# A change to a kernel

A Trainium2 kernel in raw Bass. Each change is traced through the code before it is run; then its result is given, and at the end why.

## The inputs

From the reference program:

~~~python
kernel_name = 'mk_decoder_postln_d1_seqx_r4_4b5d56'
~~~

The reference program's inputs, by name, type and shape:

~~~text
x: float32 [4, 1024, 256]
ctx_1024: float32 [4, 154, 256]
L0_attn_W_attn: float32 [256, 768]
L0_attn_b_attn: float32 [768]
L0_attn_W_proj: float32 [256, 256]
L0_attn_b_proj: float32 [256]
L0_attn_omega: float32 [16, 128]
L0_xattn_W_attn: float32 [256, 768]
L0_xattn_b_attn: float32 [768]
L0_xattn_W_proj: float32 [256, 256]
L0_xattn_b_proj: float32 [256]
L0_ffn_router_weight: float32 [16, 256]
L0_ffn_e_bias: float32 [16]
L0_ffn_gate_w: float32 [16, 128, 256]
L0_ffn_up_w: float32 [16, 128, 256]
L0_ffn_down_w: float32 [16, 256, 128]
L0_ffn_sh_gate_w: float32 [256, 256]
L0_ffn_sh_up_w: float32 [256, 256]
L0_ffn_sh_down_w: float32 [256, 256]
~~~

## The kernel

This version passes the check below. Parts that the changes do not touch are left out, as marked.

~~~python
from contextlib import ExitStack
import concourse.bass as bass
from concourse import mybir
F32 = mybir.dt.float32
BF16 = mybir.dt.bfloat16
F32R = mybir.dt.float32r
I32 = mybir.dt.int32
U32 = mybir.dt.uint32
ALU = mybir.AluOpType
ACT = mybir.ActivationFunctionType
AX = mybir.AxisListType
B, T, C = 4, 1024, 256
# ... lines 13 to 15 left out
EXPERTS, SHARED, INNER = 16, 2, 128
ALL_EXPERTS = EXPERTS + SHARED
# ... lines 18 to 20 left out
P = 128
TILE = 512
HALVES = T // TILE
CT = C // P
TB = TILE // P
# ... lines 26 to 40 left out
class Phase:
# ... lines 42 to 59 left out
    def sb(self, name, shape, dt=F32):
        return self.ctx.enter_context(self.nc.sbuf_tensor(f"{self.name}_{name}", shape, dt, side=self.side))
    def ps(self, name, shape, dt=F32):
        return self.ctx.enter_context(self.nc.psum_tensor(f"{self.name}_{name}", shape, dt))
# ... lines 64 to 141 left out
class CloseInputs:
# ... lines 143 to 148 left out
    def place(self, ph):
# ... lines 150 to 159 left out
        else:
            self.router = ph.sb("router", [P, CT, 32])
    def load_consts(self, eng, io):
# ... lines 163 to 170 left out
        else:
            eng.dma_start(self.router[:, :, :], io["router"].rearrange("(a p) e -> p a e", p=P)).then_inc(self.consts_in, 16)
# ... lines 173 to 191 left out
def project(nc, io, whole, linear):
    xT, w_d, bT_d, bv_d, v_out = io["xT1"], io["w1"], io["bT1"], io["bv1"], io["v"]
# ... lines 194 to 196 left out
    with Phase(nc, "pj") as ph:
# ... lines 198 to 214 left out
        ps_qk = ph.ps("ps_qk", [P, 2, TILE])
        ps_v = ph.ps("ps_v", [P, TB, C])
# ... lines 217 to 220 left out
        turn = ph.sem("turn")
# ... lines 222 to 232 left out
        ps_n = ph.ps("ps_n", [32, TILE])
# ... lines 234 to 238 left out
        def load_x(eng, b, half):
            eng.dma_start(x[:, half], xT[bass.ds(b * C, C), half * TILE:(half + 1) * TILE]
# ... lines 241 to 309 left out
        def _(act):
            act.wait_ge(consts_in, 16 * n_consts + START)
            nc.scalar.activation(w_hi[:, :, :], w[:, :, :], ACT.Copy).then_inc(w_hi_done, 1)
            def x_first(b, half):
# ... lines 314 to 316 left out
                nc.scalar.activation(x_hi[:, half], x[:, half], ACT.Copy).then_inc(x_hi_done, 1)
            def row(b, more):
                for half in range(HALVES):
# ... lines 320 to 328 left out
                    for s in range(NS):
# ... lines 330 to 334 left out
                        nc.scalar.activation(parts[:, half * NS + s, 0], full[:, s], ACT.Copy).then_inc(qk_first, 1)
# ... lines 336 to 345 left out
        def _(pool):
            def x_rest(b, half):
                pool.wait_ge(x_hi_done, b * HALVES + half + 1 + START)
                pool.sem_inc(turn, 1)
# ... lines 350 to 400 left out
def linear_attention(nc, io, given, closing):
    SLOTS = QUADS
    ROUNDS = NQ // SLOTS
    with Phase(nc, "la") as ph:
# ... lines 405 to 416 left out
        ps_kT, ps_qT, ps_k, ps_att = (ph.ps(n, [P, 4, P]) for n in ("ps_kT", "ps_qT", "ps_k", "ps_att"))
        ps_y = ph.ps("ps_y", [P, TILE])
        ps_stateT = ph.ps("ps_stateT", [P, TILE])
        ps_state = ph.ps("ps_state", [P, TILE])
# ... lines 421 to 606 left out
def close_attention(nc, io, stage, closing, weights=None, softmax=None):
# ... lines 608 to 613 left out
    with Phase(nc, f"cl{stage}") as ph:
# ... lines 615 to 621 left out
        xT = ph.sb("xT", [P, HALVES, CT, TILE])
        stats, moments = ph.sb("stats", [P, TB, 6]), ph.sb("moments", [P, TB, 2])
        var, power, rstd = (ph.sb(n, [P, TB]) for n in ("var", "power", "rstd"))
        ps_o = ph.ps("ps_o", [P, AHEAD, TB, C])
        ps_t = ph.ps("ps_t", [P, CT, TILE])
# ... lines 627 to 630 left out
        turn = ph.sem("turn")
        normed, stored, stored_T = (ph.sems(n, HALVES) for n in ("normed", "stored", "stored_T"))
        t_ps, t_done = ph.sem("t_ps"), ph.sem("t_done")
        if on:
# ... lines 635 to 639 left out
            ps_qk = ph.ps("ps_qk", [P, 2, TILE])
            ps_v = ph.ps("ps_v", [P, TB, C])
# ... lines 642 to 646 left out
        else:
            router = closing.router
            scoreT = ph.sb("scoreT", [P, TILE])
            score = ph.sb("score", [P, HALVES, TB, EXPERTS])
            ps_r = ph.ps("ps_r", [32, TILE])
            ps_s = ph.ps("ps_s", [P, TB, P])
            cleared = ph.sem("cleared")
            r_ps, r_done, s_ps, s_done = (ph.sem(n) for n in ("r_ps", "r_done", "s_ps", "s_done"))
# ... lines 655 to 669 left out
        def _(sp):
# ... lines 671 to 675 left out
            def batch_row(b, more):
                for half in range(HALVES):
# ... lines 678 to 685 left out
                    if not on:
                        sp.wait_ge(t_done, tile(b, half) + 1 + START)
                        sp.dma_start(io["xT3"][bass.ds(b * C, C), cols].rearrange("(a p) t -> p a t", p=P),
                                     xT[:, half]).then_inc(stored_T[half], 16)
# ... lines 690 to 719 left out
        def _(pool):
# ... lines 721 to 729 left out
            def root(b, half):
                pool.wait_ge(var_ready, tile(b, half) + 1 + START)
                pool.sem_inc(turn, 1)
                nc.gpsimd.tensor_tensor(rstd[:, :], var[:, :], power[:, :], ALU.pow).then_inc(rooted, 1)
            inputs(0, 0)
            inputs(0, 1)
            if on:
                root(0, 0)
            for b in range(B - 1):
                root(b, AHEAD % 2)
                inputs(b + 1, 0)
                root(*((b + 1, 0) if on else (b, 1)))
                if not on:
                    if b < SHARED:
                        weights.remainder(pool, nc.gpsimd, b)
                inputs(b + 1, 1)
            for half in range(AHEAD % 2, HALVES):
                root(B - 1, half)
        @blk.tensor
        def _(pe):
            pe.wait_ge(consts_in, 16 * N_CONST + START)
            def out_project(b, half):
                pe.wait_ge(scaled, tile(b, half) + 1 + START)
                wait_summed(pe, tile(b, half), AHEAD)
                for t in range(TB):
                    for a in range(CT):
                        last = nc.tensor.matmul(ps_o[:, half % AHEAD, t], yn[:, half, a, t * P:(t + 1) * P], w[:, a],
                                                start=a == 0, stop=a == CT - 1)
                last.then_inc(o_ps, 1)
            def qkv(b, half):
                n = tile(b, half)
                pe.wait_ge(t_done, n + 1 + START)
                for s in range(NS):
                    pe.wait_ge(qk_full[s % 2], use(b, half, s) + START)
                    for a in range(CT):
                        last = nc.tensor.matmul(ps_qk[:, s % 2], w_qkv[:, a, s * P:(s + 1) * P], xT[:, half, a],
# ... lines 766 to 768 left out
                for t in range(TB):
                    for a in range(CT):
                        last = nc.tensor.matmul(ps_v[:, t], xT[:, half, a, t * P:(t + 1) * P], w_qkv[:, a, 2 * C:3 * C],
                                                start=a == 0, stop=a == CT - 1)
                last.then_inc(v_ps, 1)
            def route(b, half):
                n = tile(b, half)
                pe.wait_ge(t_done, n + 1 + START)
                pe.wait_ge(r_done, n + START)
                for a in range(CT):
                    last = nc.tensor.matmul(ps_r[:, :], router[:, a], xT[:, half, a], start=a == 0, stop=a == CT - 1)
                last.then_inc(r_ps, 1)
            def turn_scores(b, half):
# ... lines 782 to 784 left out
                for t in range(TB):
                    last = nc.tensor.transpose(ps_s[:, t], scoreT[:, t * P:(t + 1) * P], ident[:, :])
                last.then_inc(s_ps, 1)
            def row(b, first, more):
                for half in range(HALVES):
                    pe.wait_ge(normed[half], b + 1 + START)
                    pe.wait_ge(t_done, tile(b, half) + START)
                    for a in range(CT):
                        for t in range(TB):
                            last = nc.tensor.transpose(ps_t[:, a, t * P:(t + 1) * P], xn[:, half, t, a * P:(a + 1) * P], ident[:, :])
                    last.then_inc(t_ps, 1)
# ... lines 796 to 798 left out
                    if more or not row_ahead:
                        out_project(b + row_ahead, half_ahead)
# ... lines 801 to 804 left out
            for half in range(AHEAD):
                out_project(0, half)
# ... lines 807 to 813 left out
        def _(act):
# ... lines 815 to 821 left out
            def store_scores(b, half):
                n = tile(b, half)
                act.wait_ge(s_ps, n + 1 + START)
                act.wait_ge(scores_out[half], b * 16 + START)
                nc.scalar.activation(score[:, half], ps_s[:, :, 0:EXPERTS], ACT.Copy).then_inc(s_done, 1)
                act.wait_ge(s_done, n + 1 + START)
                act.dma_start(io["score"][bass.ds(b * T + half * TILE, TILE)].rearrange("(n p) e -> p n e", p=P),
                              score[:, half]).then_inc(scores_out[half], 16)
            def row(b, first, more):
                for half in range(HALVES):
# ... lines 832 to 834 left out
                    act.wait_ge(t_ps, n + 1 + START)
                    if not on:
                        act.wait_ge(stored_T[half], b * 16 + START)
                    nc.scalar.activation(xT[:, half], ps_t[:, :, :], ACT.Copy).then_inc(t_done, 1)
                    if not on:
# ... lines 840 to 842 left out
                        nc.scalar.activation(scoreT[0:32, :], ps_r[:, :], ACT.Sigmoid).then_inc(r_done, 1)
# ... lines 844 to 859 left out
        def _(dve):
# ... lines 861 to 870 left out
            def sum_up(b, half):
                n = tile(b, half)
                dve.wait_ge(o_ps, n + 1 + START)
                dve.wait_ge(biased, n + 1 + START)
                dve.wait_ge(normed[1 - half], b + half + START)
                for t in range(0, TB, 2):
                    ins = nc.vector.tensor_tensor(z[:, t:t + 2], ps_o[:, half % AHEAD, t:t + 2], xb[:, half, t:t + 2], ALU.add)
                ins.then_inc(summed, 1)
                dve.wait_ge(summed, n + 1 + START)
                layernorm_stats(nc, dve, chain, z, stats, moments, var).then_inc(var_ready, 1)
            def normalise(b, half):
                dve.wait_ge(rooted, tile(b, half) + 1 + START)
                dve.wait_ge(stored[half], b * 16 + START)
                for t in range(TB):
                    ins = nc.vector.tensor_scalar(xn[:, half, t], z[:, t], moments[:, t, 0:1], rstd[:, t:t + 1],
                                                  ALU.subtract, ALU.mult)
                ins.then_inc(normed[half], 1)
# ... lines 888 to 910 left out
            def row(b, more):
                chain.restart()
                for half in range(HALVES):
                    following = (b, 1) if half == 0 else (b + 1, 0) if more else None
                    if following:
                        sum_up(*following)
                    if on:
                        split(b, half, (0, 1))
                    if following:
                        normalise(*following)
# ... lines 921 to 923 left out
            sum_up(0, 0)
            normalise(0, 0)
# ... lines 926 to 953 left out
        bank = (m + (m >= START_PIECES)) % MAX_BANKS
# ... lines 955 to 959 left out
def pieces_between(lead):
# ... lines 961 to 965 left out
    through, at, done, total = [], 0, 0, sum(order)
    for n, cost in enumerate(steps):
        at += cost
        while done < PIECES and sum(order[:done + 1]) <= total * at / sum(steps):
# ... lines 970 to 979 left out
def softmax_attention(nc, io, given, closing, zeroed):
    SLOTS = QUADS
    with Phase(nc, "sa") as ph:
# ... lines 983 to 995 left out
        ps_s = ph.ps("ps_s", [P, 2, 2, TILE])
        ps_m = ph.ps("ps_m", [P, MAX_BANKS, BANK])
        ps_y = ph.ps("ps_y", [P, TILE])
# ... lines 999 to 1004 left out
        scored = ph.sem("scored")
        expd = ph.sems("expd", 2)
        masked, summed = ph.sem("masked"), ph.sem("summed")
        turn = ph.sem("turn")
# ... lines 1009 to 1015 left out
        def after(b, g, n=1):
# ... lines 1017 to 1066 left out
        def _(pe):
# ... lines 1068 to 1091 left out
            def scores(b, g, group, u):
# ... lines 1093 to 1096 left out
                if kind == "rest":
                    for j in range(4):
                        last = nc.tensor.matmul(ps_s[32 * j:32 * j + 32, s, 0], k[g][:, j, 0:MEMW - P], q[g][:, j, queries],
                                                start=True, stop=True)
                else:
                    for jj in range(2):
# ... lines 1103 to 1105 left out
                        last = nc.tensor.matmul(ps_s[:, s, jj, 0:TILE - first], keys, q[g][:, j, queries], start=True, stop=True)
                last.then_inc(scored, 1)
# ... lines 1108 to 1166 left out
        def _(act):
            def copy_half(b, g, half):
                act.wait_ge(summed, quad_before(b, g) * HALVES + half + 1 + START)
                act.wait_ge(stored[g % 2], b * (QUADS // 2 * 16) + g // 2 * 16 + START)
                nc.scalar.activation(y[:, g % 2, half * TILE:(half + 1) * TILE], ps_y[:, :], ACT.Copy).then_inc(y_done, 1)
            ph.begun(act)
            load_k(act, 0, 1)
            with act.Fori(0, B) as b:
                for g in range(QUADS):
                    for half, kind, kb, first, units in GROUPS_OF_QUAD:
                        for u in units:
                            s, slot = u % 2, prob_slot(g, u)
                            act.wait_ge(scored, quad_before(b, g) * UNITS + u + 1 + START)
                            if kind == "rest":
                                src, dst = ps_s[:, s, 0], prob[:, slot, 0]
                            else:
                                src, dst = ps_s[:, s, :, 0:TILE - first], prob[:, slot, :, 0:TILE - first]
# ... lines 1184 to 1190 left out
        def _(pool):
# ... lines 1192 to 1199 left out
            for b in range(B):
                for g in range(QUADS):
# ... lines 1202 to 1210 left out
                    for half, kind, kb, first, units in GROUPS_OF_QUAD:
                        if kind == "causal" and kb >= half * KEY_BLOCKS:
                            for u in units:
                                pool.wait_ge(expd[u % 2], quad_before(b, g) * (UNITS // 2) + u // 2 + 1 + START)
                                pool.sem_inc(turn, 1)
# ... lines 1216 to 1260 left out
                chain.link(nc.vector.tensor_tensor(max_rest[:, :], turned, to[:, 0], ALU.subtract))
                chain.link(nc.vector.tensor_copy(to[:, 1], max_rest[:, :]))
                nc.vector.tensor_tensor(to[:, 2], max_rest[:, :], to[:, 1], ALU.subtract).then_inc(max_split, 1)
            reduce_pieces(0, 0, 0, FIRST_PIECES)
            for b in range(B):
                chain.restart()
                for g in range(QUADS):
                    quad(b, g)
EXPERT_W = 2 * C + C
DOWN = 2 * C
NT = B * HALVES
ALLB = NT * TB
ROUTE_TILES = ((0, 1), (1, 2), (2, 4), (4, 6), (6, 7), (7, 8))
N_ROUTES = len(ROUTE_TILES)
MOST_BLOCKS = 2 * TB
NLIST = 144
PAIRS = NLIST // 2
FRESH = N_ROUTES * EXPERTS
SCATTERS = TB * TOPK
ZERO_RUN = NLIST * C // NQ
def pairs_for(tile):
    last = [hi for lo, hi in ROUTE_TILES if lo <= tile < hi][0]
    return min(PAIRS, -(-(last * TB * TOPK + EXPERTS - 1) // 2))
def group_at(tile):
    return {hi - 1: g for g, (lo, hi) in enumerate(ROUTE_TILES)}.get(tile)
def scattered_by(n):
    ready = max((hi for lo, hi in ROUTE_TILES if hi <= n + 1), default=0) * SCATTERS
    return min(ready, (n + 1) * SCATTERS - 3) if n < NT - 1 else NT * SCATTERS
class Places:
    def __init__(self, ph):
        self.weight = ph.sb("weight", [P, ALLB, TOPK])
        self.row = ph.sb("row", [P, ALLB, TOPK], I32)
        self.first = ph.sb("first", [1, NLIST], I32)
def close_and_place(nc, io, closing, table, places, zeroed):
# ... lines 1295 to 1304 stand in the diff
        e_bias, score = ph.sb("e_bias", [P, MOST_BLOCKS, EXPERTS]), ph.sb("score", [P, ALLB, EXPERTS])
        earlier_group = ph.sb("earlier_group", [P, GROUPS, GROUPS])
        expert = ph.sb("expert", [P, EXPERTS])
        until_f32 = ph.sb("until_f32", [P, P])
        until, every = ph.sb("until", [P, P], BF16), ph.sb("every", [P, P], BF16)
        minus_first, list_rows = ph.sb("minus_first", [FRESH, 1]), ph.sb("list_rows", [FRESH, NLIST])
        silu, h = ph.sb("silu", [P, 2, TILE]), ph.sb("h", [P, H_SLOTS, TILE])
        acc = ph.sb("acc", [P, 2, TB, C])
        biased, rank, carried = (ph.sb(n, [P, MOST_BLOCKS, EXPERTS]) for n in ("biased", "rank", "carried"))
        couples = ph.sb("couples", [P, MOST_BLOCKS, GROUPS, 6])
        gsum, place = (ph.sb(n, [P, MOST_BLOCKS, GROUPS]) for n in ("gsum", "place"))
        above, level = (ph.sb(n, [P, MOST_BLOCKS, GROUPS, GROUPS]) for n in ("above", "level"))
        largest, chosen = ph.sb("largest", [P, MOST_BLOCKS, 8]), ph.sb("chosen", [P, MOST_BLOCKS, 8], U32)
        chosen_f32 = ph.sb("chosen_f32", [P, MOST_BLOCKS, TOPK])
        match, found = (ph.sb(n, [P, MOST_BLOCKS, TOPK, EXPERTS]) for n in ("match", "found"))
        kept_b = ph.sb("kept_b", [P, MOST_BLOCKS + 1, EXPERTS], BF16)
        four, wsum = ph.sb("four", [P, MOST_BLOCKS, TOPK]), ph.sb("wsum", [P, MOST_BLOCKS])
        ones16 = ph.sb("ones16", [P, EXPERTS])
        counts, held, earlier = ([ph.sb(f"{n}{i}", [P, EXPERTS]) for i in range(2)] for n in ("counts", "held", "earlier"))
        whole = ph.sb("whole", [P, EXPERTS], I32)
        base, gap, none_new = (ph.sb(n, [P, EXPERTS]) for n in ("base", "gap", "none_new"))
        fresh, fresh_end = ph.sb("fresh", [P, N_ROUTES, EXPERTS]), ph.sb("fresh_end", [P, N_ROUTES, EXPERTS])
# ... lines 1327 to 1335 stand in the diff
        scaled, biased_x, o_ps, summed, var_ready, rooted = (
            ph.sem(n) for n in ("scaled", "biased_x", "o_ps", "summed", "var_ready", "rooted"))
        shifted, normed, t_ps, t_done, s_ps, scored = (ph.sem(n) for n in ("shifted", "normed", "t_ps", "t_done", "s_ps", "scored"))
        g_ps, u_ps, silu_done, multiplied, d_ps, added = (ph.sem(n) for n in ("g_ps", "u_ps", "silu_done", "multiplied", "d_ps", "added"))
        acc_out = ph.sems("acc_out", 2)
        kept_done, rank_ps, placed = ph.sem("kept_done"), ph.sem("rank_ps"), ph.sem("placed")
        scattered = ph.sem("scattered")
        fresh_done, fresh_ps, spans_done, first_ps = (ph.sem(n) for n in ("fresh_done", "fresh_ps", "spans_done", "first_ps"))
        blk = ph.block()
        @blk.sync
        def _(sp):
            sp.dma_start(den[:, :], den_rows(io, B - 1)).then_inc(den_in, 16)
            sp.wait_ge(den_inv, 1)
            sp.dma_start(inv_rows(io, B - 1), den[:, :]).then_inc(inv_out, 16)
            sp.dma_start(e_bias[:, :, :], io["e_bias"][:, 0:MOST_BLOCKS]).then_inc(route_in, 16)
            sp.dma_start(expert[:, :], io["expert"]).then_inc(route_in, 16)
            sp.dma_start(earlier_group[:, :, :], io["earlier_group"]).then_inc(route_in, 16)
            sp.dma_start(until_f32[:, :], io["until"]).then_inc(until_in, 16)
            for e in range(SHARED):
                sp.dma_start(table[:, e * EXPERT_W:(e + 1) * EXPERT_W], io["experts"][:, e]).then_inc(shared_in, 16)
            sp.dma_start(minus_first[:, :], io["minus_first"]).then_inc(tables_in, 16)
            sp.dma_start(list_rows[:, :], io["list_rows"]).then_inc(tables_in, 16)
            for n in range(NT + 2):
                if n + 2 < NT:
                    b, half = divmod(n + 2, HALVES)
                    if b == B - 1:
                        sp.wait_ge(inv_out, 16)
                    sp.wait_ge(summed, n + 1)
                    closing.load(sp, io, b, half)
                if 1 <= n <= NT:
                    for e in range(SHARED + (n - 1) * EXPERTS // NT, SHARED + n * EXPERTS // NT):
                        sp.dma_start(table[:, e * EXPERT_W:(e + 1) * EXPERT_W], io["experts"][:, e]).then_inc(tables_in, 16)
                if n >= 2:
                    sp.wait_ge(added, (n - 1) * 2)
                    sp.dma_start(io["shared"][(n - 2) * TILE:(n - 1) * TILE].rearrange("(n p) c -> p n c", p=P),
                                 acc[:, n % 2]).then_inc(acc_out[n % 2], 16)
            for slot in range(2):
                sp.wait_ge(acc_out[slot], NT // 2 * 16)
        @blk.tensor
        def _(pe):
            def out_project(n):
                pe.wait_ge(scaled, n + 1)
                if n:
                    pe.wait_ge(summed, n)
                for t in range(TB):
                    for a in range(CT):
                        last = nc.tensor.matmul(ps_o[:, t], y[:, n % HALVES, a, t * P:(t + 1) * P], w[:, a], start=a == 0, stop=a == CT - 1)
                last.then_inc(o_ps, 1)
# ... lines 1384 to 1401 stand in the diff
                n = (ROUTE_TILES[g][1] - ROUTE_TILES[g][0]) * TB
                out = ps_rank[g % 2][:, 0:(n + 1) * EXPERTS]
                kinds = kept_b[:, :, :].rearrange("p n e -> p (n e)")
                if g == 0:
                    pe.wait_ge(ranks_cast, 3)
                pe.wait_ge(kept_done, g + 1)
                nc.tensor.matmul(out, every[:, :], kinds[:, 0:(n + 1) * EXPERTS], start=True, stop=False, skip_group_check=True)
                for m in range(2, n + 1):
                    nc.tensor.matmul(out[:, m * EXPERTS:], every[:, :], kinds[:, EXPERTS:(n + 2 - m) * EXPERTS],
                                     start=False, stop=False, skip_group_check=True)
                nc.tensor.matmul(out[:, 0:n * EXPERTS], until[:, :], kinds[:, EXPERTS:(n + 1) * EXPERTS],
                                 start=False, stop=True, skip_group_check=True).then_inc(rank_ps, 1)
            def gate_up(n, e):
                k = n * SHARED + e
                if n == 0:
                    pe.wait_ge(shared_in, SHARED * 16)
                for part, ps, ready, freed in ((0, ps_g, g_ps, silu_done), (INNER, ps_u, u_ps, multiplied)):
                    if k:
# ... lines 1420 to 1426 stand in the diff
                if n or half:
                    pe.wait_ge(added, n * 2 + half)
                for t in range(2):
                    for e in range(SHARED):
                        at = (half * 2 + t) * P
                        last = nc.tensor.matmul(ps_d[:, t], h[:, (n * SHARED + e) % H_SLOTS, at:at + P],
                                                table[:, e * EXPERT_W + DOWN:(e + 1) * EXPERT_W], start=e == 0, stop=e == SHARED - 1)
# ... lines 1434 to 1447 stand in the diff
                    gate_up(n - 1, 0)
                if n < NT and group_at(n) is not None:
                    count(group_at(n))
                if 1 <= n <= NT:
                    gate_up(n - 1, 1)
            pe.wait_ge(tables_in, (2 + EXPERTS) * 16)
            pe.wait_ge(fresh_done, N_ROUTES)
            for s, rows in enumerate((fresh, fresh_end)):
                last = nc.tensor.transpose(ps_t[0:FRESH, s, 0:P], rows[:, :, :].rearrange("p g e -> p (g e)"), ident[:, :])
            last.then_inc(fresh_ps, 1)
            pe.wait_ge(spans_done, 1)
            nc.tensor.matmul(ps_g[0:1, 0:NLIST], minus_first[:, :], unended[:, :], start=True, stop=True).then_inc(first_ps, 1)
        @blk.scalar
        def _(act):
            def normalise(n):
                act.wait_ge(shifted, n + 1)
                for t in range(TB):
                    last = nc.scalar.activation(xn[:, n, t], xn[:, n, t], ACT.Identity, bias=shift[:, n % 2, t:t + 1],
                                                scale=rstd[:, n % 2, t:t + 1])
                last.then_inc(normed, 1)
            def activate(k):
                act.wait_ge(g_ps, k + 1)
# ... lines 1470 to 1489 stand in the diff
            pool.wait_ge(power_set, 1)
            def root(n):
                pool.wait_ge(var_ready, n + 1)
                nc.gpsimd.tensor_tensor(rstd[:, n % 2], var[:, n % 2], power[:, :], ALU.pow).then_inc(rooted, 1)
            def scatter(first, end):
                for m in range(first, end):
                    block, i = divmod(m, TOPK)
                    n, t = divmod(block, TB)
                    if m == 0:
                        pool.wait_ge(zeroed, 16 * NQ)
                    if (t, i) == (0, 0):
                        pool.wait_ge(placed, [g for g, (lo, hi) in enumerate(ROUTE_TILES) if lo <= n < hi][0] + 1)
# ... lines 1502 to 1511 stand in the diff
        @blk.vector
        def _(dve):
            chain = Chain(dve, chain_sem)
            tt, ts = nc.vector.tensor_tensor, nc.vector.tensor_scalar
            link = chain.link
            def prepare(n):
                half = n % HALVES
                dve.wait_ge(landed[half], (n // HALVES + 1) * 16 * LOADS + START)
                tt(y[:, half], y[:, half], inv[:, half], ALU.mult).then_inc(scaled, 1)
                tt(x[:, half], x[:, half], bias[:, :, :], ALU.add).then_inc(biased_x, 1)
            def sum_up(n):
                dve.wait_ge(o_ps, n + 1)
                dve.wait_ge(biased_x, n + 1)
                for t in range(0, TB, 2):
                    last = tt(xn[:, n, t:t + 2], ps_o[:, t:t + 2], x[:, n % HALVES, t:t + 2], ALU.add)
                last.then_inc(summed, 1)
                dve.wait_ge(summed, n + 1)
                if n >= 2:
                    dve.wait_ge(normed, n - 1)
                layernorm_stats(nc, dve, chain, xn[:, n], stats[:, n % 2], moments[:, n % 2], var[:, n % 2]).then_inc(var_ready, 1)
            def centre(n):
                dve.wait_ge(rooted, n + 1)
                nc.vector.scalar_tensor_tensor(shift[:, n % 2], moments[:, n % 2, :, 0], -1.0, rstd[:, n % 2], ALU.mult, ALU.mult).then_inc(shifted, 1)
            def choose(g):
                lo, hi = (tile * TB for tile in ROUTE_TILES[g])
                n = hi - lo
                dve.wait_ge(scored, ROUTE_TILES[g][1])
                link(tt(biased[:, 0:n], score[:, lo:hi], e_bias[:, 0:n], ALU.add))
                members = biased[:, 0:n].rearrange("p n (g m) -> p n g m", g=GROUPS)
                pairs = couples[:, 0:n]
                tt(pairs[:, :, :, 0:3], members[:, :, :, 0:3], members[:, :, :, 1:4], ALU.add)
                tt(pairs[:, :, :, 3:5], members[:, :, :, 0:2], members[:, :, :, 2:4], ALU.add)
                link(tt(pairs[:, :, :, 5:6], members[:, :, :, 0:1], members[:, :, :, 3:4], ALU.add))
                link(nc.vector.tensor_reduce(gsum[:, 0:n], pairs, AX.X, ALU.max))
# ... lines 1546 to 1553 left out
                link(tt(members, members, place[:, 0:n].unsqueeze(3).broadcast_to([P, n, GROUPS, EXPERTS // GROUPS]), ALU.mult))
# ... lines 1555 to 1562 left out
                wide = [P, n, TOPK, EXPERTS]
# ... lines 1564 to 1567 left out
                with nc.allow_low_precision(reason="a sum of four flags of which at most one is set"):
                    nc.vector.tensor_reduce(kept_b[:, 1:n + 1], match[:, 0:n].rearrange("p n i e -> p n e i"), AX.X, ALU.add).then_inc(kept_done, 1)
            def weigh(g):
                lo, hi = (tile * TB for tile in ROUTE_TILES[g])
                n = hi - lo
                wide = [P, n, TOPK, EXPERTS]
                link(tt(found[:, 0:n], match[:, 0:n], score[:, lo:hi].unsqueeze(2).broadcast_to(wide), ALU.mult))
# ... lines 1575 to 1580 left out
            def place_tokens(g):
# ... lines 1582 to 1585 left out
                run = fresh_end[:, g - 1, EXPERTS - 1:EXPERTS] if g else 0.0
                dve.wait_ge(rank_ps, g + 1)
                seen = ps_rank[g % 2][:, 0:(n + 1) * EXPERTS].rearrange("p (n e) -> p n e", e=EXPERTS)
                wide = [P, n, TOPK, EXPERTS]
                def each(row):
                    return row.unsqueeze(1).broadcast_to([P, n, EXPERTS])
# ... lines 1592 to 1602 left out
                link(tt(rank[:, 0:n], rank[:, 0:n], each(base[:, :]), ALU.add))
                link(tt(rank[:, 0:n], rank[:, 0:n], carried[:, 0:n], ALU.add))
                link(tt(found[:, 0:n], match[:, 0:n], rank[:, 0:n].unsqueeze(2).broadcast_to(wide), ALU.mult))
                link(nc.vector.tensor_reduce(four[:, 0:n], found[:, 0:n], AX.X, ALU.add))
                ts(places.row[:, lo:hi], four[:, 0:n], -1.0, None, ALU.add).then_inc(placed, 1)
                link(ts(none_new[:, :], fresh[:, g], 0.0, None, ALU.is_equal))
                link(tt(none_new[:, :], none_new[:, :], gap[:, :], ALU.mult))
                link(tt(earlier[(g + 1) % 2][:, :], base[:, :], none_new[:, :], ALU.add))
                dve.sem_inc(fresh_done, 1)
            def multiply(k):
                dve.wait_ge(silu_done, k + 1)
                dve.wait_ge(u_ps, k + 1)
                if k >= H_SLOTS:
                    dve.wait_ge(d_ps, ((k - H_SLOTS) // SHARED + 1) * 2)
                tt(h[:, k % H_SLOTS], silu[:, k % 2], ps_u[:, :], ALU.mult).then_inc(multiplied, 1)
            def add_up(n, half):
                dve.wait_ge(d_ps, n * 2 + half + 1)
                if n >= 2 and half == 0:
                    dve.wait_ge(acc_out[n % 2], n // 2 * 16)
                rows = slice(half * 2, half * 2 + 2)
                tt(acc[:, n % 2, rows], ps_d[:, :, :], xn[:, n, rows], ALU.add).then_inc(added, 1)
            nc.vector.memset(every[:, :], 1.0).then_inc(ranks_cast, 1)
            nc.vector.memset(kept_b[:, 0], 0.0).then_inc(ranks_cast, 1)
            nc.vector.memset(ones16[:, :], 1.0)
            nc.vector.memset(counts[0][:, :], 0.0)
            nc.vector.memset(held[0][:, :], 0.0)
            link(nc.vector.memset(earlier[0][:, :], 0.0))
            dve.wait_ge(consts_in, 16 * closing.n_const + START)
            prepare(0)
            dve.wait_ge(den_in, 16)
            nc.vector.reciprocal(den[:, :], den[:, :]).then_inc(den_inv, 1)
            prepare(1)
            sum_up(0)
            centre(0)
# ... lines 1637 to 1650 stand in the diff
                    multiply((n - 1) * SHARED)
                if g is not None:
                    place_tokens(g)
# ... lines 1654 to 1663 stand in the diff
            link(nc.vector.tensor_copy(starts[:, :], ps_t[0:FRESH, 0, 0:1]))
            link(tt(starts[:, :], ends[:, :], starts[:, :], ALU.subtract))
            link(ts(begun[:, :], list_rows[:, :], starts[:, 0:1], None, ALU.is_ge))
            nc.vector.scalar_tensor_tensor(unended[:, :], list_rows[:, :], ends[:, 0:1], begun[:, :], ALU.is_ge, ALU.subtract).then_inc(spans_done, 1)
            dve.wait_ge(first_ps, 1)
            link(nc.vector.tensor_copy(places.first[:, :], ps_g[0:1, 0:NLIST]))
def routed_experts(nc, io, table, places):
    SLOTS = 4
    ROW_SLOTS = 8
    LOADED = 4
    COLS = 2 * P
    with Phase(nc, "mo") as ph:
        ident = ph.sb("ident", [P, P])
        rows = ph.sb("rows", [P, ROW_SLOTS, 2, C])
        xT = ph.sb("xT", [P, 2, CT, COLS])
        silu = ph.sb("silu", [P, 2, 2, INNER])
        h = ph.sb("h", [P, 2, 2, INNER])
        hT = ph.sb("hT", [P, 2, COLS])
        y = ph.sb("y", [P, SLOTS, 2, C])
        picked = ph.sb("picked", [P, 2, TOPK, TB, C])
        acc = ph.sb("acc", [P, 2, TB, C])
        xo = ph.sb("xo", [P, 2, TB, C])
        stats, moments = ph.sb("stats", [P, TB, 6]), ph.sb("moments", [P, TB, 2])
        var, power, rstd = (ph.sb(n, [P, TB]) for n in ("var", "power", "rstd"))
        ps_x, ps_gu, ps_h, ps_o = (ph.ps(n, [P, 2, TILE]) for n in ("ps_x", "ps_gu", "ps_h", "ps_o"))
        ident_in, chain_sem, power_set = ph.sem("ident_in"), ph.chain_sem(), ph.sem("power_set")
        rows_in, y_out = ph.sems("rows_in", ROW_SLOTS), ph.sems("y_out", SLOTS)
        x_ps, x_taken = ph.sem("x_ps"), ph.sem("x_taken")
        gu_ps, silu_done, multiplied = ph.sem("gu_ps"), ph.sem("silu_done"), ph.sem("multiplied")
        h_ps, h_taken, o_ps, y_done = (ph.sem(n) for n in ("h_ps", "h_taken", "o_ps", "y_done"))
        acc_in, gathered, combined = ph.sems("acc_in", NT), ph.sems("gathered", 2 * TOPK), ph.sem("combined")
        var_ready, rooted, normed = ph.sem("var_ready"), ph.sem("rooted"), ph.sem("normed")
        stored = ph.sems("stored", 2)
        blk = ph.block()
# ... lines 1698 to 1702 left out
        def _(sp):
# ... lines 1704 to 1720 left out
            for q in range(PAIRS):
# ... lines 1722 to 1725 left out
                while closed < NT and combine_at(closed, TOPK - 1) + 6 <= q:
                    store_out(closed)
                    if closed + 2 < NT:
                        load_acc(closed + 2)
                    closed += 1
            for n in range(closed, NT):
                store_out(n)
                if n + 2 < NT:
# ... lines 1734 to 1736 left out
            for half in range(2):
                sp.wait_ge(stored[half], NT // 2 * 16)
        @blk.tensor
        def _(pe):
            first = {}
            def turn_x(q):
# ... lines 1743 to 1745 left out
                for a in range(CT):
                    for s in range(2):
                        at = a * COLS + s * P
                        last = nc.tensor.transpose(ps_x[:, q % 2, at:at + P], rows[:, q % ROW_SLOTS, s, a * P:(a + 1) * P], ident[:, :])
                last.then_inc(x_ps, 1)
            def gate_up(q):
# ... lines 1752 to 1760 left out
                for s in range(2):
                    for a in range(CT):
                        at = bass.ds(first[2 * q + s] + a * C, C)
                        last = nc.tensor.matmul(ps_gu[:, q % 2, s * C:(s + 1) * C], xT[:, q % 2, a, s * P:(s + 1) * P], table[:, at],
# ... lines 1765 to 1773 left out
            def project_down(q):
# ... lines 1775 to 1777 left out
                for s in range(2):
                    last = nc.tensor.matmul(ps_o[:, q % 2, s * C:(s + 1) * C], hT[:, q % 2, s * P:(s + 1) * P],
                                            table[:, bass.ds(first[2 * q + s] + DOWN, C)], start=True, stop=True)
# ... lines 1781 to 1795 left out
        def _(act):
            def take_x(q):
# ... lines 1798 to 1800 left out
                nc.scalar.activation(xT[:, q % 2].rearrange("p a t -> p (a t)"), ps_x[:, q % 2], ACT.Copy).then_inc(x_taken, 1)
            def activate(q):
# ... lines 1803 to 1805 left out
                gates = ps_gu[:, q % 2].rearrange("p (s c) -> p s c", s=2)[:, :, 0:INNER]
                nc.scalar.activation(silu[:, q % 2], gates, ACT.Silu).then_inc(silu_done, 1)
            def take_h(q):
# ... lines 1809 to 1811 left out
                nc.scalar.activation(hT[:, q % 2], ps_h[:, q % 2, 0:COLS], ACT.Copy).then_inc(h_taken, 1)
            def take_y(q):
# ... lines 1814 to 1816 left out
                nc.scalar.activation(y[:, q % SLOTS].rearrange("p s c -> p (s c)"), ps_o[:, q % 2], ACT.Copy).then_inc(y_done, 1)
# ... lines 1818 to 1830 left out
        def _(pool):
            nc.gpsimd.memset(power[:, :], -0.5).then_inc(power_set, 1)
            pool.wait_ge(power_set, 1)
            def root(n):
                pool.wait_ge(var_ready, n + 1)
                nc.gpsimd.tensor_tensor(rstd[:, :], var[:, :], power[:, :], ALU.pow).then_inc(rooted, 1)
            def fetch(n, i):
# ... lines 1838 to 1842 left out
                for t in range(TB):
                    at = places.row[:, n * TB + t, i:i + 1]
                    nc.gpsimd.indirect_dma_start(picked[:, n % 2, i, t], None, io["ys"][0:pairs_for(n) * COLS],
                                                 bass.IndirectOffsetOnAxis(ap=at, axis=0)).then_inc(gathered[n % 2 * TOPK + i], 16)
            for n in range(NT):
                late = n and pairs_for(n) <= combine_at(n - 1, TOPK - 1)
                if n and not late:
                    root(n - 1)
                fetch(n, 0)
                fetch(n, 1)
                if late:
                    root(n - 1)
                fetch(n, 2)
                fetch(n, 3)
            root(NT - 1)
        @blk.vector
        def _(dve):
            chain = Chain(dve, chain_sem)
            tt, ts = nc.vector.tensor_tensor, nc.vector.tensor_scalar
            def multiply(q):
# ... lines 1863 to 1865 left out
                ups = ps_gu[:, q % 2].rearrange("p (s c) -> p s c", s=2)[:, :, INNER:2 * INNER]
# ... lines 1867 to 1890 left out
            for n in range(NT):
                for i in range(TOPK):
                    due.setdefault(combine_at(n, i), []).append((n, i))
            def closing(q):
# ... lines 1895 to 1898 left out
                for n in range(NT):
# ... lines 1900 to 1906 left out
            for q in range(PAIRS, combine_at(NT - 1, TOPK - 1) + 5):
# ... lines 1908 to 1919 left out
def decoder_layer(nc, io):
# ... lines 1921 to 1923 left out
    with Phase(nc, "all") as whole:
# ... lines 1925 to 1942 left out
        with Phase(nc, "mh") as ph:
            table = ph.sb("table", [P, ALL_EXPERTS * EXPERT_W])
            places = Places(ph)
            close_and_place(nc, io, second, table, places, zeroed)
            second_tiles.close()
            routed_experts(nc, io, table, places)
def lay_out(x, ctx_1024, L0_attn_W_attn, L0_attn_b_attn, L0_attn_W_proj, L0_attn_b_proj, L0_attn_omega,
# ... lines 1950 to 1983 left out
    a["router"] = np.zeros((C, 32), np.float32)
    a["router"][:, 0:EXPERTS] = np.asarray(L0_ffn_router_weight).T
    a["e_bias"] = rows(rows(L0_ffn_e_bias, B * BLOCKS), P)
    columns = []
    for routed, shared in ((L0_ffn_gate_w, L0_ffn_sh_gate_w), (L0_ffn_up_w, L0_ffn_sh_up_w)):
        both = np.concatenate([np.asarray(shared).reshape(SHARED, INNER, C), np.asarray(routed)])
        columns.append(both.reshape(ALL_EXPERTS, INNER, CT, P).transpose(3, 0, 2, 1))
    gate_up = np.stack(columns, axis=3).reshape(P, ALL_EXPERTS, 2 * C)
    down = np.concatenate([np.asarray(L0_ffn_sh_down_w).reshape(C, SHARED, INNER).transpose(1, 0, 2), np.asarray(L0_ffn_down_w)])
    a["experts"] = np.concatenate([gate_up, down.transpose(2, 0, 1)], axis=2)
    a["until"] = (np.arange(P)[:, None] <= np.arange(P)[None]).astype(np.float32)
    a["expert"] = rows(np.arange(EXPERTS, dtype=np.float32), P)
    a["earlier_group"] = rows((np.arange(GROUPS)[None] < np.arange(GROUPS)[:, None]).astype(np.float32), P)
    a["list_rows"] = rows(np.arange(NLIST, dtype=np.float32) * P, FRESH)
    a["minus_first"] = -(SHARED + np.arange(FRESH) % EXPERTS).astype(np.float32)[:, None] * EXPERT_W
# ... lines 1999 to 2020 left out
~~~

## The check

Each version is built for the chip and then run in the instruction-level simulator with its race detector on. The run must end, and the outputs must be finite and agree with the reference within bounds. A version can fail by a data race, a semaphore race, a deadlock, NaN or inf, wrong values, a read of memory that it has not written, or a refusal by the build. The simulator fills memory that was never written with NaN and refuses most reads of bytes that still belong to an earlier tile.

## Change 1, to the kernel above

~~~diff
--- before.py
+++ after.py
@@ -1295,10 +1295,11 @@
     w, bias, ident, y, inv, x, router = closing.w, closing.bias, closing.ident, closing.y, closing.inv, closing.x, closing.router
     consts_in, landed, LOADS = closing.consts_in, closing.landed, closing.LOADS
     H_SLOTS = 4
+    XT_SLOTS = 3
     with Phase(nc, "ms") as ph:
         den = ph.sb("den", [P, P])
         xn = ph.sb("xn", [P, NT, TB, C])
-        xT = ph.sb("xT", [P, HALVES, CT, TILE])
+        xT = ph.sb("xT", [P, XT_SLOTS, CT, TILE])
         stats, moments = ph.sb("stats", [P, 2, TB, 6]), ph.sb("moments", [P, 2, TB, 2])
         var, rstd, shift = (ph.sb(n, [P, 2, TB]) for n in ("var", "rstd", "shift"))
         power = ph.sb("power", [P, TB])
@@ -1327,9 +1328,9 @@
         starts, ends = ph.sb("starts", [FRESH, 1]), ph.sb("ends", [FRESH, 1])
         begun, unended = ph.sb("begun", [FRESH, NLIST]), ph.sb("unended", [FRESH, NLIST])
         ps_o, ps_d, ps_t = ph.ps("ps_o", [P, TB, C]), ph.ps("ps_d", [P, 2, C]), ph.ps("ps_t", [P, CT, TILE])
-        ps_s, ps_g, ps_u = (ph.ps(n, [P, TILE]) for n in ("ps_s", "ps_g", "ps_u"))
-        ps_score = ps_s[:, 0:2 * TB * EXPERTS].rearrange("p (s t e) -> p s t e", s=2, t=TB)
-        ps_rank = [ps_s[:, (2 * TB + g * (MOST_BLOCKS + 1)) * EXPERTS:(2 * TB + (g + 1) * (MOST_BLOCKS + 1)) * EXPERTS] for g in range(2)]
+        ps_r, ps_g, ps_u = (ph.ps(n, [P, TILE]) for n in ("ps_r", "ps_g", "ps_u"))
+        ps_score = ps_t[:, 0, 0:TB * EXPERTS].rearrange("p (t e) -> p t e", t=TB)
+        ps_rank = [ps_r[:, g * TILE // 2:(g + 1) * TILE // 2] for g in range(2)]
         den_in, den_inv, inv_out = ph.sem("den_in"), ph.sem("den_inv"), ph.sem("inv_out")
         shared_in, route_in, until_in, tables_in = ph.sem("shared_in"), ph.sem("route_in"), ph.sem("until_in"), ph.sem("tables_in")
         ranks_cast, chain_sem, power_set = ph.sem("ranks_cast"), ph.chain_sem(), ph.sem("power_set")
@@ -1384,18 +1385,16 @@
             def turn(n):
                 pe.wait_ge(normed, n + 1)
                 if n:
-                    pe.wait_ge(t_done, n)
+                    pe.wait_ge(scored, n)
                 for a in range(CT):
                     for t in range(TB):
                         last = nc.tensor.transpose(ps_t[:, a, t * P:(t + 1) * P], xn[:, n, t, a * P:(a + 1) * P], ident[:, :])
                 last.then_inc(t_ps, 1)
             def rate(n):
                 pe.wait_ge(t_done, n + 1)
-                if n >= 2:
-                    pe.wait_ge(scored, n - 1)
                 for t in range(TB):
                     for a in range(CT):
-                        last = nc.tensor.matmul(ps_score[:, n % 2, t], xT[:, n % 2, a, t * P:(t + 1) * P], router[:, a, 0:EXPERTS],
+                        last = nc.tensor.matmul(ps_score[:, t], xT[:, n % XT_SLOTS, a, t * P:(t + 1) * P], router[:, a, 0:EXPERTS],
                                                 start=a == 0, stop=a == CT - 1)
                 last.then_inc(s_ps, 1)
             def count(g):
@@ -1420,7 +1419,7 @@
                         pe.wait_ge(freed, k)
                     for a in range(CT):
                         at = e * EXPERT_W + a * C + part
-                        last = nc.tensor.matmul(ps[:, :], table[:, at:at + INNER], xT[:, n % 2, a], start=a == 0, stop=a == CT - 1)
+                        last = nc.tensor.matmul(ps[:, :], table[:, at:at + INNER], xT[:, n % XT_SLOTS, a], start=a == 0, stop=a == CT - 1)
                     last.then_inc(ready, 1)
             def project_down(n, half):
                 pe.wait_ge(multiplied, (n + 1) * SHARED)
@@ -1434,14 +1433,17 @@
                 last.then_inc(d_ps, 1)
             pe.wait_ge(consts_in, 16 * closing.n_const + START)
             out_project(0)
+            out_project(1)
+            turn(0)
+            rate(0)
             for n in range(NT + 2):
-                if n < NT:
-                    turn(n)
-                    rate(n)
+                if n + 1 < NT:
+                    turn(n + 1)
+                    rate(n + 1)
                 if n >= 2:
                     project_down(n - 2, 0)
-                if n + 1 < NT:
-                    out_project(n + 1)
+                if n + 2 < NT:
+                    out_project(n + 2)
                 if n >= 2:
                     project_down(n - 2, 1)
                 if 1 <= n <= NT:
@@ -1470,20 +1472,24 @@
                 if k >= 2:
                     act.wait_ge(multiplied, k - 1)
                 nc.scalar.activation(silu[:, k % 2], ps_g[:, :], ACT.Silu).then_inc(silu_done, 1)
+            def take_turned(n):
+                act.wait_ge(t_ps, n + 1)
+                if n >= XT_SLOTS:
+                    act.wait_ge(u_ps, (n - XT_SLOTS + 1) * SHARED)
+                nc.scalar.activation(xT[:, n % XT_SLOTS], ps_t[:, :, :], ACT.Copy).then_inc(t_done, 1)
+                act.wait_ge(s_ps, n + 1)
+                nc.scalar.activation(score[:, n * TB:(n + 1) * TB], ps_score, ACT.Sigmoid).then_inc(scored, 1)
             normalise(0)
+            take_turned(0)
+            normalise(1)
             for n in range(NT + 1):
-                if n < NT:
-                    act.wait_ge(t_ps, n + 1)
-                    if n >= 2:
-                        act.wait_ge(u_ps, (n - 1) * SHARED)
-                    nc.scalar.activation(xT[:, n % 2], ps_t[:, :, :], ACT.Copy).then_inc(t_done, 1)
-                    act.wait_ge(s_ps, n + 1)
-                    nc.scalar.activation(score[:, n * TB:(n + 1) * TB], ps_score[:, n % 2], ACT.Sigmoid).then_inc(scored, 1)
+                if n + 1 < NT:
+                    take_turned(n + 1)
                 if n:
                     activate((n - 1) * SHARED)
                     activate((n - 1) * SHARED + 1)
-                if n + 1 < NT:
-                    normalise(n + 1)
+                if n + 2 < NT:
+                    normalise(n + 2)
         @blk.gpsimd
         def _(pool):
             nc.gpsimd.memset(power[:, :], -0.5).then_inc(power_set, 1)
@@ -1502,10 +1508,11 @@
                     rows = places.row[:, block, i:i + 1]
                     nc.gpsimd.indirect_dma_start(io["xs"], bass.IndirectOffsetOnAxis(ap=rows, axis=0), xn[:, n, t], None).then_inc(scattered, 16)
             root(0)
+            root(1)
             done = 0
             for n in range(NT):
-                if n + 1 < NT:
-                    root(n + 1)
+                if n + 2 < NT:
+                    root(n + 2)
                 scatter(done, scattered_by(n))
                 done = scattered_by(n)
             pool.wait_ge(scattered, NT * SCATTERS * 16)
@@ -1637,14 +1644,17 @@
             dve.wait_ge(until_in, 16)
             nc.vector.tensor_copy(until[:, :], until_f32[:, :]).then_inc(ranks_cast, 1)
             dve.wait_ge(route_in, 48)
+            sum_up(1)
+            centre(1)
+            prepare(2)
             for n in range(NT + 2):
                 g = group_at(n)
                 if g is not None:
                     choose(g)
                 if n >= 2:
                     add_up(n - 2, 0)
-                if n + 1 < NT:
-                    sum_up(n + 1)
+                if n + 2 < NT:
+                    sum_up(n + 2)
                 if n >= 2:
                     add_up(n - 2, 1)
                 if 1 <= n <= NT:
@@ -1654,10 +1664,10 @@
                     weigh(g)
                 if 1 <= n <= NT:
                     multiply((n - 1) * SHARED + 1)
-                if n + 1 < NT:
-                    centre(n + 1)
                 if n + 2 < NT:
-                    prepare(n + 2)
+                    centre(n + 2)
+                if n + 3 < NT:
+                    prepare(n + 3)
             dve.wait_ge(tables_in, (2 + EXPERTS) * 16)
             dve.wait_ge(fresh_ps, 1)
             nc.vector.tensor_copy(ends[:, :], ps_t[0:FRESH, 1, 0:1])
~~~

### Trace

1. The diff, hunk by hunk.
 - H1: `XT_SLOTS = 3`; `xT` goes from 2 to 3 slots of [CT, TILE].
 - H2: `ps_s` becomes `ps_r`; `ps_score` moves into `ps_t[:, 0, 0:64]`; `ps_rank` becomes two 256-column halves of `ps_r`.
 - H3: `turn(n)` waits `scored` n instead of `t_done` n; `rate` loses its `scored` n-1 wait and the n % 2 index.
 - H4: `gate_up` reads `xT[:, n % XT_SLOTS]`.
 - H5: PE runs `out_project(1)`, `turn(0)`, `rate(0)` ahead, then turn/rate of n+1 and `out_project(n + 2)` in trip n.
 - H6: ACT gets `take_turned`, one tile ahead; `normalise` two ahead.
 - H7: Pool `root` two ahead.
 - H8, H9: DVE `sum_up` and `centre` two ahead, `prepare` three ahead.

2. Shapes and space. `TB*EXPERTS` = 64 columns, so `ps_score` is [P, 4, 16], the shape of `score[:, n*TB:(n+1)*TB]`. `g * TILE // 2` gives 0 and 256; the largest rank output is 9*16 = 144 columns, within 256. PSUM: `ps_o` 2 banks, `ps_d` 1, `ps_t` 2, `ps_r`, `ps_g`, `ps_u` 3, total 8 as before. SBUF grows by 2*512*4 = 4096 bytes a partition. The table is 55296 bytes, `xn` 32768, `xT` 12288, `h` and `acc` 8192 each; the `CloseInputs` allocations are left out, so the total cannot be formed. The printed tiles come nowhere near 208 KiB, so the growth gives no ground for a refusal.

3. Does the score matmul overwrite turned data that ACT still needs? `rate(n)` opens with `pe.wait_ge(t_done, n + 1)`, and `t_done` is incremented by the copy of all of `ps_t`. For n=0: transposes, `t_ps`=1, copy, `t_done`=1, scores into bank 0, `s_ps`=1, Sigmoid, `scored`=1. Then `turn(1)` waits `scored` 1. For n=7 it waits `scored` 7. PE never writes either bank of `ps_t` while ACT reads one, so the collision the Trainium skill's PSUM page describes has no opening. The removed `scored` n-1 wait in `rate` is replaced by the stronger wait in `turn(n)`, earlier on the same queue.

4. The accumulate bits. Each score group is two matmuls, `start=a == 0`, closed before the next t starts; a start clears the bank's bits but not its data, and no other group is open in that bank. The turned data has already been copied. In `ps_r`, `count(g)` is one group from `start=True` to `stop=True`, and PE does not interleave another writer into that bank. The clear hurts nothing.

5. Is DVE reading one half of `ps_r` while PE writes the other half of the same bank? `count(g+1)` waits `kept_done` g+2, raised by `choose(g+1)`, which DVE issues after `place_tokens(g)`. The rank results pass through linked operations before `sem_inc(fresh_done)`; the first reads of `seen` are left out, but later printed links consume `rank` derived from them. The tail matmul writes `ps_g`, not `ps_r`. With scores gone from this bank, look-ahead scoring can no longer meet a rank read there. Separate halves are enough.

6. xT reuse. `take_turned(n)` writes slot n % 3 after `u_ps` ≥ (n-2)*2 for n ≥ 3. n=3: `u_ps` ≥ 2, both up products of tile 0; each gate product precedes its up product on PE, and PE matmuls complete in order. n=5: `u_ps` ≥ 6, tile 2. n=7: `u_ps` ≥ 10, tile 4. The other reader, `rate(n-3)`, is covered because ACT waited `s_ps` n-2 itself. `gate_up(n - 1, ...)` reads slot (n-1) % 3, while `take_turned(n+1)` in the same trip writes (n+1) % 3: for n=4, slots 0 and 2. Different.

7. The two-deep statistics slots, now that `sum_up` runs two ahead. `sum_up(2)` in DVE trip 0 writes `stats`, `moments` and `var` slot 0. `centre(0)` has read `moments`, behind `rooted` 1, so `root(0)` has read `var`. Then `root(2)` writes `rstd[:, 0]` and `centre(2)` writes `shift[:, 0]`, both read by `normalise(0)`. In `sum_up(2)`, `dve.wait_ge(normed, n - 1)` asks for `normed` 1 before `var_ready` 3, so both writes follow. For n=7: `normed` ≥ 6, `normalise(5)`. Held at every trip.

8. The y/x/inv slots. SP loads tile n+2 after `summed` n+1, which implies `out_project(n)`, both prepares and the x read. `prepare(2)` in the DVE prologue needs SP trip 0, `summed` 1, set by `sum_up(0)`. `prepare(3)` in trip 0 needs SP trip 1, `summed` 2, set by `sum_up(1)` in the prologue. In general `prepare(n+3)` needs SP trip n+1, which needs `summed` n+2 and, from trip n, `added` (n-1)*2. `sum_up(n+1)` and `add_up(n-2, 1)` both lie earlier on DVE. The `inv_out` wait starts at tile 6 and depends only on `den_inv` of the prologue.

9. Deadlock, prologue. DVE: prepare 0, reciprocal, prepare 1, `sum_up(0)` (PE `out_project(0)`), `centre(0)` (Pool `root(0)`), `sum_up(1)`. PE `out_project(1)` needs `scaled` 2 and `summed` 1, available. `root(1)` needs `var_ready` 2, set. `turn(0)` needs ACT `normalise(0)`; `take_turned(0)` and `rate(0)` alternate through `t_done` and `s_ps`. `normalise(1)` needs `shifted` 2. All advance.

10. Deadlock, trip 0. PE `turn(1)` needs `normed` 2 and `scored` 1; `out_project(2)` needs `scaled` 3 from prologue `prepare(2)`. DVE `choose(0)` needs `scored` 1; `sum_up(2)` needs `o_ps` 3; `place_tokens(0)` needs `count(0)`, next on PE. `centre(2)` needs `root(2)`, which Pool issues before its trip 0 scatter. No ring.

11. Trip 3. PE `turn(4)` needs `normed` 5: ACT trip 2 ends with `normalise(4)`, after activates 2 and 3. Those need `gate_up(1, ...)` of PE trip 2. `shifted` 5 comes from DVE trip 2. `project_down(1, 0)` needs `multiplied` 4, DVE trip 2. `out_project(5)` needs `summed` 5 and `scaled` 6, DVE trip 2. `project_down(1, 1)` needs `added` 3 from `add_up(1, 0)`, which precedes `sum_up(5)` on DVE; `sum_up(5)` needs the `out_project(5)` already issued. `gate_up(2, 0)`, k=4: `silu_done` 4 and `multiplied` 4. `count(2)` needs `kept_done` 3 from the start of DVE trip 3. `gate_up(2, 1)` needs `multiplied` 5, and `multiply(4)` stands before `place_tokens`. Pool `root(5)` follows only trip 2 scatters, whose `placed` count is at most 2, set by DVE trip 1. No cycle.

12. Last trips. PE trip 6: `turn(7)`, with no `out_project(8)`. Trip 7: `count(5)` needs `choose(5)`, `scored` 8, from `take_turned(7)` in ACT trip 6. Trips 8 and 9 finish `gate_up(7)` and the downs of tiles 6 and 7. ACT trip 8 activates 14 and 15. Roots, centres and prepares each reach exactly 7. The tail transposes into `ps_t` wait `fresh_done` 6; `place_tokens(5)` follows `choose(5)`, hence the last Sigmoid read of `ps_t`. Clean.

13. The new reads have writers: `rate` and `gate_up` read slots only after `t_done`; `score` is read only after `scored`; scatters read `xn` after `placed`, which follows `normed` through `scored`. The ACT operands in `take_turned` are PSUM to SBUF, legal for that engine.

14. Weighing: no fault was found. The riskiest new access is `rate` writing scores into `ps_t` bank 0, closed on one side by `pe.wait_ge(t_done, n + 1)` and on the other by `pe.wait_ge(scored, n)` in `turn`. Remaining doubt lies in the unseen allocation total and the left-out rank reads. The forecast is a pass.

Verdict before the run: it passes the check (chance of passing: 90 in 100).

### Result

The version passed the check. It also gave the right result on a Trainium2 chip.

## Why change 1 passed

A near version failed with a data race:

~~~text
PsumBankConflict: PSUM bank conflict (core 0): Activation READ(ms_ps_s) and the earlier PE WRITE(ms_ps_s) both use PSUM bank 5, partitions 0-31, and nothing orders them: the earlier instruction is PE instruction #6458 and engine Activation is only synchronized with PE instructions through #6448.
Prior Instruction I-13750 :  PE Matmult out=[dt.float32@ms_ps_s_set+160:[[512, 128], [1, 48]]] in=[dt.bfloat16@ms_kept_b_set+16:[[144, 128], [1, 48]], dt.bfloat16@ms_every_set:[[128, 128], [1, 128]]] start_tensor_calc=False stop_tensor_calc=False tile_size=(128, 128) tile_position=(0, 0) 
[cut]
~~~

From that version to this one:

~~~diff
--- before.py
+++ after.py
@@ -1329,7 +1329,7 @@
         begun, unended = ph.sb("begun", [FRESH, NLIST]), ph.sb("unended", [FRESH, NLIST])
         ps_o, ps_d, ps_t = ph.ps("ps_o", [P, TB, C]), ph.ps("ps_d", [P, 2, C]), ph.ps("ps_t", [P, CT, TILE])
-        ps_s, ps_g, ps_u = (ph.ps(n, [P, TILE]) for n in ("ps_s", "ps_g", "ps_u"))
-        ps_score = ps_s[:, 0:2 * TB * EXPERTS].rearrange("p (s t e) -> p s t e", s=2, t=TB)
-        ps_rank = [ps_s[:, (2 * TB + g * (MOST_BLOCKS + 1)) * EXPERTS:(2 * TB + (g + 1) * (MOST_BLOCKS + 1)) * EXPERTS] for g in range(2)]
+        ps_r, ps_g, ps_u = (ph.ps(n, [P, TILE]) for n in ("ps_r", "ps_g", "ps_u"))
+        ps_score = ps_t[:, 0, 0:TB * EXPERTS].rearrange("p (t e) -> p t e", t=TB)
+        ps_rank = [ps_r[:, g * TILE // 2:(g + 1) * TILE // 2] for g in range(2)]
         den_in, den_inv, inv_out = ph.sem("den_in"), ph.sem("den_inv"), ph.sem("inv_out")
         shared_in, route_in, until_in, tables_in = ph.sem("shared_in"), ph.sem("route_in"), ph.sem("until_in"), ph.sem("tables_in")
@@ -1386,5 +1386,5 @@
                 pe.wait_ge(normed, n + 1)
                 if n:
-                    pe.wait_ge(t_done, n)
+                    pe.wait_ge(scored, n)
                 for a in range(CT):
                     for t in range(TB):
@@ -1393,9 +1393,7 @@
             def rate(n):
                 pe.wait_ge(t_done, n + 1)
-                if n >= 2:
-                    pe.wait_ge(scored, n - 1)
                 for t in range(TB):
                     for a in range(CT):
-                        last = nc.tensor.matmul(ps_score[:, n % 2, t], xT[:, n % XT_SLOTS, a, t * P:(t + 1) * P], router[:, a, 0:EXPERTS],
+                        last = nc.tensor.matmul(ps_score[:, t], xT[:, n % XT_SLOTS, a, t * P:(t + 1) * P], router[:, a, 0:EXPERTS],
                                                 start=a == 0, stop=a == CT - 1)
                 last.then_inc(s_ps, 1)
@@ -1481,5 +1479,5 @@
                 nc.scalar.activation(xT[:, n % XT_SLOTS], ps_t[:, :, :], ACT.Copy).then_inc(t_done, 1)
                 act.wait_ge(s_ps, n + 1)
-                nc.scalar.activation(score[:, n * TB:(n + 1) * TB], ps_score[:, n % 2], ACT.Sigmoid).then_inc(scored, 1)
+                nc.scalar.activation(score[:, n * TB:(n + 1) * TB], ps_score, ACT.Sigmoid).then_inc(scored, 1)
             normalise(0)
             take_turned(0)
~~~

The decider is stated by the Trainium skill's PSUM page: two engines may not touch one bank in the same quadrant at once, even in disjoint columns. The weak place was running `rate(n + 1)` before `count(group_at(n))`.

Before change 1, the last scores issued ahead of `count(g)` were those of the group's last tile. Its `kept_done` wait leads to `choose(g)`, whose `dve.wait_ge(scored, ROUTE_TILES[g][1])` covers their Sigmoid. With look-ahead, that chain says nothing of tile n+1.

The near version kept scores and ranks together in `ps_s`. In the message PE writes `ms_kept_b` times `ms_every` at +160, 48 columns wide: the m=2 matmul of an even, one-tile `count`. The gap of ten instructions from #6448 to #6458 fits eight matmuls of `out_project(2)` plus two of `count(0)`. The reader is thus likely the Sigmoid of tile 1.

This version gives the ranks their own bank, `ps_r`, and puts scores in bank 0 of `ps_t`. There `pe.wait_ge(t_done, n + 1)` in `rate` holds the scores until the copy has read the turned tile, and `pe.wait_ge(scored, n)` in `turn` holds the next transposes until the Sigmoid has read the scores.

The trace in hindsight. The forecast was right. Steps 3 and 5 decided it: the `t_done` and `scored` waits hold the `rate` and `turn` writes of `ps_t` behind ACT's reads, and scores no longer share a bank with ranks. Step 5 asked only about a DVE rank read; the near version's message shows the other pair, an ACT score read against a PE rank write. Its conclusion that the scores have left the bank closes that too. No step's conclusion proved to be false, but the last sentence of step 5 is loose: the two halves of `ps_r` share one bank, so it is the order through `kept_done`, not the separate columns, that keeps rank reads and rank writes apart.

Step 5 leaned on left-out lines for the first reads of `seen`, and step 2 could not form the SBUF total. The pass settles the space doubt for the build; for the rank reads it shows only that the simulator found no race.

To carry over. When PE work for tile n+1 is moved ahead of another PE write to the same PSUM bank, check that the write's waits cover the reader of tile n+1, not only of tile n; disjoint columns do not help.
